# A change to a kernel

A Trainium2 kernel in Tile. Each change is traced through the code before it is run; then its result is given, and at the end why.

## The inputs

From the reference program:

~~~python
kernel_name = 'mk_adaln_d2_jaxref_r8_4f40ed'
~~~

The reference program's inputs, by name, type and shape:

~~~text
L0_attn_x: float32 [16, 512, 128]
L0_attn_w_attn: float32 [128, 384]
L0_attn_w_proj: float32 [128, 128]
L0_ffn_W_r: float32 [128, 128]
L0_ffn_W_k: float32 [128, 128]
L0_ffn_W_v: float32 [128, 128]
L0_ffn_mu_r: float32 [128]
L0_ffn_mu_k: float32 [128]
L0_c: float32 [16, 128]
L0_wmod: float32 [128, 768]
L1_attn_Wq: float32 [128, 128]
L1_attn_Wk: float32 [128, 128]
L1_attn_Wv: float32 [128, 128]
L1_attn_Wg: float32 [128, 128]
L1_attn_Wo: float32 [128, 128]
L1_attn_gn_w: float32 [128]
L1_attn_gn_b: float32 [128]
L1_ffn_Wqkv: float32 [384, 128]
L1_ffn_bqkv: float32 [384]
L1_ffn_Wo: float32 [128, 128]
L1_ffn_bo: float32 [128]
L1_ffn_g1: float32 [128]
L1_ffn_be1: float32 [128]
L1_ffn_g2: float32 [128]
L1_ffn_be2: float32 [128]
L1_ffn_Wg: float32 [8, 128]
L1_ffn_W1: float32 [8, 128, 512]
L1_ffn_b1: float32 [8, 512]
L1_ffn_W2: float32 [8, 512, 128]
L1_ffn_b2: float32 [8, 128]
L1_c: float32 [16, 128]
L1_wmod: float32 [128, 768]
~~~

## The kernel

This version passes the check below. Parts that the changes do not touch are left out, as marked.

~~~python
import math
from contextlib import ExitStack
import numpy as np
import concourse.bass as bass
import concourse.tile as tile
from concourse import mybir
from concourse._compat import with_exitstack
from concourse.masks import make_identity
F32 = mybir.dt.float32
BF16 = mybir.dt.bfloat16
U32, I32 = mybir.dt.uint32, mybir.dt.int32
AF = mybir.ActivationFunctionType
ALU = mybir.AluOpType
AX = mybir.AxisListType
P = 128
B, T, C = 16, 512, 128
NH, HD = 16, 8
MH, MD = 4, 32
NE, DF = 8, 512
NFC = DF // P
NBLK = 16
CH = 32
NCH = T // CH
NG = T // P
NC = P // CH
HV = HD + 1
RG, RH = 4, 4
# ... lines 28 to 33 stand in the diff
LN_EPS = 1e-5
# ... lines 35 to 51 stand in the diff
B_C1, B_WMOD1, B_Q, B_K, B_V, B_G, B_O, B_QKV, B_O2, B_GATE, B_END = np.cumsum(
# ... lines 53 to 62 stand in the diff
    c = np.zeros((P, K_END), f32)
    r = np.arange(P)
    c[:, K_BLK : K_BLK + P] = r[:, None] // HD == r[None, :] // HD
    c[:, K_OWN : K_OWN + RH * HV] = r[:, None] % RH == np.arange(RH * HV)[None, :] // HV
    c[:, K_HEAD : K_HEAD + RH] = r[:, None] % RH == np.arange(RH)[None, :]
    c[:, K_CAUSAL : K_CAUSAL + CH] = r[:, None] % CH <= np.arange(CH)[None, :]
    c[:, K_RANK : K_RANK + NE] = NE - np.arange(NE, dtype=f32)
    same = r[:, None] % DUO // B == r[None, :] % DUO // B
    c[:, K_MASK : K_MASK + P] = np.where(same, f32(0.0), f32(NEG))
    time = np.arange(T).reshape(NC, NG, CH).transpose(1, 0, 2).ravel()
    inv_freq = f32(1.0) / f32(10000.0) ** (np.arange(0, HD, 2, dtype=f32) / f32(HD))
    freqs = inv_freq[r % (RH * HD) // RH % (HD // 2)][:, None] * time.astype(f32)[None, :]
    head = r // (RH * HD) * RH + r % RH
    gamma = 1.0 - 2.0 ** (-5.0 - head.astype(np.float64))
    decay = gamma[:, None] ** (time.astype(np.float64) - T // 2)[None, :]
    for a, by in enumerate((decay * HD**-0.5, 1.0 / decay)):
        c[:, K_COS + a * T : K_COS + (a + 1) * T] = np.cos(freqs) * by
# ... lines 80 to 92 stand in the diff
def queued(chains, apart, width):
    chains, whole, running, begin, free = iter(chains), [], [], 0.0, 0.0
    until = dict.fromkeys("PVAG", 0.0)
    while True:
        while len(whole) < width and (steps := next(chains, None)) is not None:
            chain = Chain(steps, max(begin, free))
            whole.append(chain)
            running.append(chain)
            begin = chain.ready + apart
        if not running:
            return
        first = min(running, key=lambda chain: chain.ready)
        took = next(first.steps, None)
        if took is None:
            running.remove(first)
            if first.of is None:
# ... lines 109 to 118 stand in the diff
            running.remove(first)
            running += [Chain(steps, first.ready, first) for steps in took]
            continue
        for stage in took.split(";"):
            ends = [first.ready]
            for part in stage.split("|"):
                engine, us = part.lstrip("+")[0], float(part.lstrip("+")[1:])
                end = max(first.ready, until.get(engine, 0.0)) + us
                if engine in until:
                    until[engine] = end
# ... lines 129 to 145 stand in the diff
    mm = nc.tensor.matmul
    tt, ts = nc.vector.tensor_tensor, nc.vector.tensor_scalar
# ... lines 148 to 154 stand in the diff
    vec_sb = cp.tile([P, NVEC], F32, name="vec_sb")
    con = cp.tile([P, K_END], F32, name="con")
    wb_sb = cp.tile([P, B_END], F32, name="wb_sb")
    nc.scalar.dma_start(out=wa_sb, in_=wa)
    nc.scalar.dma_start(out=con, in_=const)
    nc.scalar.dma_start(out=vec_sb, in_=vec)
    nc.scalar.dma_start(out=wb_sb, in_=wb)
    blocks = ExitStack()
    wk = blocks.enter_context(tc.tile_pool(name="work", bufs=1))
    rp = blocks.enter_context(tc.tile_pool(name="rec", bufs=1))
    p1 = blocks.enter_context(tc.tile_pool(name="ps1", bufs=1, space=bass.MemoryType.PSUM))
    def bank_at(n):
        return p1.tile([P, T], F32, tag=f"bank{n}", name="bank")
    turn = [0]
# ... lines 169 to 171 left out
    def own(b, shape, tag, bufs=1):
        return wk.tile(shape, F32, tag=f"{tag}{b % WIDTH}", name=tag, bufs=bufs)
    def of_set(a, shape, tag):
        return wk.tile(shape, F32, tag=f"{tag}_{a}", name=tag, bufs=1)
    def work(tag, b, bufs=1):
        return own(b, [P, T], tag, bufs)
    free_values, free_sets, free_scores = list(range(NVAL)), list(range(NATT)), [0]
    free_banks = list(range(NBANK))
    def taken(free):
        while not free:
            yield "D0.5"
        return free.pop(0)
    held = {}
    def banks(n):
        while len(free_banks) < n:
            yield "D0.5"
        got = []
        for _ in range(n):
            at = free_banks.pop(0)
            t = bank_at(at)
            held[id(t)] = (at, t)
            got.append(t)
        return got
    def bank():
        (t,) = yield from banks(1)
        return t
    def back(*tiles):
        for t in tiles:
            free_banks.append(held.pop(id(t))[0])
# ... lines 201 to 204 left out
    X = {b: loaded(b) for b in range(WIDTH)}
    def wcol(sb, at, n=C):
        return sb[:, at : at + n]
    def v(i):
        return vec_sb[:, i : i + 1]
    def groups(t):
        return t.rearrange("p (g m) -> p g m", m=P)
    ident = cp.tile([P, P], F32, name="ident")
# ... lines 213 to 217 left out
    lneps = cp.tile([P, 1], F32, name="lneps")
    nc.gpsimd.memset(lneps, LN_EPS)
    eps4 = cp.tile([P, NG], F32, name="eps4")
    nc.gpsimd.memset(eps4, LN_EPS)
    power = cp.tile([P, NG], F32, name="power")
# ... lines 223 to 231 left out
    for n in range(NVAL):
# ... lines 233 to 241 left out
        v_rows.append(dp.tile([CH, NCH, NH * HV], F32, name=f"v_rows{n}"))
# ... lines 243 to 266 left out
    def modulation(sb, at_c, at_w, name):
# ... lines 268 to 271 left out
        ps = next_bank()
# ... lines 273 to 284 left out
        for i in (2, 5):
# ... lines 286 to 289 left out
            size = cp.tile([P, B], F32, name=f"{name}_a{i}")
            stt(size, g, -1.0, g, ALU.mult, ALU.max)
            stt(g, size, 0.25, sign, ALU.max, ALU.mult)
        return m
    mod0 = modulation(wa_sb, A_C0, A_WMOD0, "mod0")
    mod1 = modulation(wb_sb, B_C1, B_WMOD1, "mod1")
    gbe2 = cp.tile([P, B], F32, name="gbe2")
    ts(gbe2, mod1[:, 5, :], v(V_BE2), None, ALU.mult)
# ... lines 298 to 304 stand in the diff
        for n, m in enumerate(some):
            nc.tensor.transpose(ps[0:B, n * C : (n + 1) * C], m, ident)
        nc.vector.tensor_copy(
# ... lines 308 to 313 stand in the diff
    ts(wend[:, 2], wcol(wb_sb, B_O), 0.5, None, ALU.mult)
    def apart(group, inst):
        tc.declare_no_dep(inst, group=group, reason="rows of different tokens")
        tc.add_to_no_dep_group(group, inst)
    def normed(b, xn):
        st = own(b, [P, NG, 6], "st")
        mv = own(b, [P, NG, 2], "mv")
        for g in range(NG):
# ... lines 322 to 325 left out
        rs = own(b, [P, NG], "rs")
# ... lines 327 to 339 left out
    def turned(xn, b, m, i, dst, parts):
        ps = yield from bank()
        for g in range(NG):
            nc.tensor.transpose(parts(ps)[:, g], xn[:, g, :], ident)
        yield "P0.9"
        nc.scalar.activation(
            dst, ps, AF.Identity, bias=m[:, i, b : b + 1], scale=m[:, i + 1, b : b + 1]
        )
        back(ps)
        yield "A0.8"
    def norm(b, m, i, dst, parts):
# ... lines 351 to 370 stand in the diff
        return ch % NG * NC + ch // NG
    def by_token(ps, src, w):
        for g in range(NG):
            mm(
                groups(ps)[:, g, :],
                lhsT=groups(src)[:, g, :],
# ... lines 377 to 380 left out
    def spread_values(b, h, wv, a):
        vt, vh, vc, vr = values[a], v_heads[a], v_chunks[a], v_rows[a]
        v_ps = yield from bank()
# ... lines 384 to 390 left out
        rows = vt.rearrange("p g n k -> p g (n k)")
# ... lines 392 to 394 left out
        for c in range(NC):
            at = slice(c * CH, (c + 1) * CH)
# ... lines 397 to 403 left out
    def masked(a, k):
        t = of_set(a, [P, NCH, RH, CH], "kh")
        for n in range(RH):
            nc.scalar.activation(
# ... lines 408 to 410 left out
                scale=con[:, K_HEAD + n : K_HEAD + n + 1],
            )
        return t
    def attended(b, own_values, q, k):
        vh, vc = v_heads[own_values], v_chunks[own_values]
        own_set = yield from taken(free_sets)
        state, o_ps = states[own_set], []
# ... lines 418 to 581 left out
        o_ps, halves = yield from attended(b, own_values, *qk)
# ... lines 583 to 613 left out
        mm(k_ps, lhsT=wcol(wa_sb, A_K), rhs=xk, start=True, stop=True)
# ... lines 615 to 617 left out
        nc.scalar.activation(th, r_ps, AF.Tanh, scale=0.5)
# ... lines 619 to 662 left out
        nc.scalar.activation(gate, g_ps, AF.Tanh, scale=0.5)
# ... lines 664 to 667 left out
        o_ps, halves = yield from attended(b, own_values, *qk)
# ... lines 669 to 694 left out
    def router_weights():
# ... lines 696 to 720 left out
        for at, n, rhs in ((0, C, ident), (C, NE, wgc[:, 0, :])):
# ... lines 722 to 731 left out
        back(wo_ps, bo_ps)
        yield "V0.5"
    def both_layers(b):
        w = yield from linear_attention(b)
        yield from channel_mix(b, w)
        yield from retention(b, w)
        res, xn = work("ex", b), groups(work("q", b))
# ... lines 739 to 784 stand in the diff
        k_own.append(t)
# ... lines 786 to 791 stand in the diff
        return [t[:, 0 : 2 * CE].rearrange("p (g k) -> p g k", k=CE) for t in ps]
    def attention(i):
# ... lines 794 to 810 stand in the diff
        q = work("q")
        nc.scalar.activation(q, qk_ps[0], AF.Identity, bias=v(V_BQ))
        ko, ao = k_own[i % 2], att_own[i % 2]
        for n in range(MH):
            rows = slice(n * MD, (n + 1) * MD)
            src = duos(qk_ps[1])[rows]
            if n % 2:
                ts(ko[rows, :, n], src, vec_sb[rows, V_BK : V_BK + 1], None, ALU.add)
            else:
# ... lines 820 to 826 stand in the diff
                lhsT=groups(h)[:, g],
                rhs=w_end[:, 1],
                start=True,
                stop=True,
            )
        yield "P1.2|A2.1|V1.5"
# ... lines 833 to 842 stand in the diff
                mm(
                    s_ps[d * DUO : (d + 1) * DUO, g * P : (g + 1) * P],
                    lhsT=q[:, t0 : t0 + DUO],
                    rhs=ko[:, g * ND + d].rearrange("p n m -> p (n m)"),
                    start=True,
                    stop=True,
                )
        yield "A0.9|P1.9"
        sc = work("sc")
        stt(
            groups(sc),
            groups(s_ps),
            1.0 / math.sqrt(MD),
            mask.unsqueeze(1).to_broadcast([P, 4, P]),
# ... lines 857 to 863 stand in the diff
            duos(sc), duos(sc), top.unsqueeze(2).to_broadcast([P, MH * 4, DUO]), ALU.subtract
        )
# ... lines 866 to 872 stand in the diff
        nc.gpsimd.tensor_tensor(
            duos(sc), duos(sc), tot.unsqueeze(2).to_broadcast([P, MH * 4, DUO]), ALU.mult
        )
        yield "G1.1"
        att = work("att")
        nc.vector.transpose(att, sc)
        yield "V0.7"
        for d in range(ND):
# ... lines 881 to 887 stand in the diff
                    ot_ps[n * MD : (n + 1) * MD, g * P : (g + 1) * P],
                    lhsT=vt[:, g, n * MD : (n + 1) * MD],
                    rhs=ao[:, g * MH + n].rearrange("p d m -> p (d m)"),
                    start=True,
                    stop=True,
                )
# ... lines 894 to 901 stand in the diff
                lhsT=groups(o)[:, g],
                rhs=w_end[:, 0],
                start=True,
                stop=True,
            )
        yield "P1.2"
# ... lines 908 to 931 stand in the diff
            nc.vector.bn_stats(st[:, g, :], r[:, g, 0:C])
        for g in range(4):
            nc.vector.bn_aggr(mv[:, g, :], st[:, g, :])
        yield "V1.8"
        rs = small([P, 4], "r_rs")
        nc.gpsimd.tensor_tensor(rs, mv[:, :, 1], eps4, ALU.add)
        nc.gpsimd.tensor_tensor(rs, rs, power, ALU.pow)
        yield "G1.3"
# ... lines 940 to 955 stand in the diff
            r[:, :, C:],
            rs.unsqueeze(2).to_broadcast([P, 4, NE]),
            ALU.mult,
        )
        nc.vector.tensor_tensor(
            eq, eq, wgc[:, 1, :].unsqueeze(1).to_broadcast([P, 4, NE]), ALU.add
        )
        top = small([P, 4], "top4")
        nc.vector.tensor_reduce(top, eq, AX.X, ALU.max)
        yield "A1.6|V0.6"
        nc.vector.tensor_tensor(
            eq, eq, top.unsqueeze(2).to_broadcast([P, 4, NE]), ALU.is_equal
        )
        nc.vector.tensor_tensor(
            eq, eq, wcol(con, K_RANK, NE).unsqueeze(1).to_broadcast([P, 4, NE]), ALU.mult
        )
        first, hot = small([P, 4], "first"), small([P, 4, NE], "hot", BF16)
        nc.vector.tensor_reduce(first, eq, AX.X, ALU.max)
        yield "V0.6"
# ... lines 975 to 982 stand in the diff
        yield "P0.3"
# ... lines 984 to 990 stand in the diff
            cnt.rearrange("p e g -> p (e g)"),
            0.0,
            ALU.mult,
# ... lines 994 to 999 stand in the diff
            pos,
            pos_ps[:, 0 : 4 * NE].rearrange("p (g e) -> p g e", e=NE),
# ... lines 1002 to 1191 stand in the diff
                a_ps[:, a * P : (a + 1) * P],
                AF.Identity,
# ... lines 1194 to 1214 stand in the diff
    a = {name: np.asarray(value) for name, value in inputs.items()}
    def packed(*columns):
        return np.ascontiguousarray(np.concatenate(columns, axis=1))
    natural = np.arange(C).reshape(RG, RH, HD)
    by_i = natural.transpose(0, 2, 1).ravel()
# ... lines 1220 to 1243 left out
    vec = packed(
        *(
            a[name].reshape(-1, C).T
            for name in (
                "L0_ffn_mu_r",
                "L0_ffn_mu_k",
                "L1_attn_gn_w",
                "L1_attn_gn_b",
                "L1_ffn_bqkv",
                "L1_ffn_bo",
                "L1_ffn_g1",
# ... lines 1255 to 1270 stand in the diff
    )
    arrays = {
        "x": np.ascontiguousarray(a["L0_attn_x"]),
        "wa": wa,
        "wb": wb,
        "vec": vec,
        "wex": experts,
# ... lines 1278 to 1280 left out
    args = [
        nc.dram_tensor(
# ... lines 1283 to 1286 left out
    args.append(nc.dram_tensor("out_x", (B, T, C), F32, kind="ExternalOutput").ap())
# ... lines 1288 to 1293 left out
~~~

## The check

Each version is built for the chip and then run in the instruction-level simulator with its race detector on. The run must end, and the outputs must be finite and agree with the reference within bounds. A version can fail by a data race, a semaphore race, a deadlock, NaN or inf, wrong values, a read of memory that it has not written, or a refusal by the build. The simulator fills memory that was never written with NaN and refuses most reads of bytes that still belong to an earlier tile. Tile gives a tile its slot at its first write; tiles of one tag take their slots in the order in which the code first writes them, while other ready work may be reordered; a deadlock over slots is found when the kernel is built.

## Change 1, to the kernel above

~~~diff
--- before.py
+++ after.py
@@ -28,6 +28,7 @@
 GRP = 8
 DUO = 2 * B
 WIDTH = 4
+NTILE = 4
 NBANK = 6
 NVAL, NATT = 3, 2
 ND = P // DUO
@@ -35,17 +36,19 @@
 DEN_EPS = 1e-6
 NEG = -1e30
 TS = 2 * P
-NFULL = B * T // TS
-NSLOT = NFULL + NE - 1
-REGION = B * T
-R_X, R_G, R_RES, R_END = np.cumsum([0, C, C, C]).tolist()
-E_W1, E_W2, E_NB1, E_OUT, E_END = np.cumsum([0, DF, DF, NFC, 1]).tolist()
-NONE = 1e6
+REGION = B * T + TS
+SPARE = NE * REGION
+FIRST, PICKS = 5, 2
+NPAIR = (B * T // TS) - PICKS * (NBLK - FIRST + 1)
+NSLOT = NPAIR + NE - 1
+NPART = NPAIR * 2
+R_X, R_ID, R_G, R_RES, R_END = np.cumsum([0, C, 1, C, C]).tolist()
+E_W1, E_W2, E_B1, E_B2, E_END = np.cumsum([0, DF, DF, NFC, 1]).tolist()
+NONE = 1 << 20
 V_MUR, V_MUK, V_GNW, V_GNB, V_BQ, V_BK, V_BV, V_BO, V_G1, V_BE1, V_G2, V_BE2 = range(12)
-V_B2 = 12
-V_B1 = V_B2 + NE
-NVEC = V_B1 + NE * NFC
+NVEC = 12
 NMOD = 7
+NGATE = NMOD - 1
 A_C0, A_WMOD0, A_ATTN, A_PROJ, A_R, A_K, A_V, A_END = np.cumsum(
     [0, B, 6 * C, 3 * C, C, C, C, C]
 ).tolist()
@@ -53,10 +56,10 @@
     [0, B, 6 * C, C, C, C, C, C, 3 * C, C, NE]
 ).tolist()
 (
-    K_BLK, K_OWN, K_HEAD, K_CAUSAL, K_RANK, K_MASK, K_COS, K_SIN, K_TRI, K_TOK, K_ROW, K_FILL, K_REG,
-    K_EXP, K_END,
+    K_BLK, K_OWN, K_HEAD, K_CAUSAL, K_RANK, K_MASK, K_COS, K_SIN, K_TRI, K_TOK, K_SLOT, K_FILL, K_REG,
+    K_NEXT, K_TIE, K_EXP, K_END,
 ) = np.cumsum(
-    [0, P, RH * HV, RH, CH, NE, P, 2 * T, 2 * T, P, 8 * NBLK, 1, T * B // P, 2 * NE, 2 * NE]
+    [0, P, RH * HV, RH, CH, NE, P, 2 * T, 2 * T, P, 4 * NBLK, NSLOT, NPART, NE, 2 * NE, 2 * NE, 2 * NE]
 ).tolist()
 def constants():
     f32 = np.float32
@@ -80,13 +83,17 @@
         c[:, K_SIN + a * T : K_SIN + (a + 1) * T] = np.sin(freqs) * by
     c[:, K_TRI : K_TRI + P] = r[:, None] < r[None, :]
     group = np.arange(4 * NBLK)
-    c[:, K_TOK : K_TOK + 8 * NBLK : 2] = (r % B * T + r // B)[:, None] + GRP * group[None, :]
-    c[:, K_TOK + 1 : K_TOK + 8 * NBLK : 2] = r[:, None] + P * group[None, :]
-    c[:, K_ROW] = r
-    c[:, K_FILL : K_FILL + T * B // P] = P * np.arange(T * B // P)
-    c[:, K_REG : K_REG + 2 * NE] = REGION * (np.arange(2 * NE) % NE)
-    c[:, K_EXP : K_EXP + 2 * NE] = np.arange(2 * NE) % NE
+    c[:, K_TOK : K_TOK + 4 * NBLK] = (r % B * T + r // B)[:, None] + GRP * group[None, :]
+    c[:, K_SLOT : K_SLOT + NSLOT] = np.arange(NSLOT)
+    c[:, K_FILL : K_FILL + NPART] = P * np.arange(NPART)
+    place = np.arange(2 * NE)
+    c[:, K_REG : K_REG + NE] = REGION * np.arange(NE)
+    c[:, K_NEXT : K_NEXT + 2 * NE] = REGION * (place % NE) + TS * (place // NE)
+    c[:, K_TIE : K_TIE + 2 * NE] = place / (2 * NE)
+    c[:, K_EXP : K_EXP + 2 * NE] = place % NE
     return c
+class Begun(list):
+    pass
 class Chain:
     def __init__(self, steps, ready, of=None):
         self.steps, self.ready, self.of, self.parts = steps, ready, of, 0
@@ -109,10 +116,18 @@
                 assert first is whole.pop(0), "a chain's buffers are those of the one that ends first"
                 free = first.ready
                 continue
+            if first.of is first:
+                continue
             first.of.parts -= 1
             first.of.ready = max(first.of.ready, first.ready)
             if first.of.parts == 0:
                 running.append(first.of)
+            continue
+        if isinstance(took, Begun):
+            for steps in took:
+                chain = Chain(steps, first.ready)
+                chain.of = chain
+                running.append(chain)
             continue
         if not isinstance(took, str):
             first.parts = len(took)
@@ -129,17 +144,6 @@
                 if part[0] != "+":
                     ends.append(end)
             first.ready = max(ends) + 0.1
-def staggered(chains, apart):
-    chains, running, step = iter(chains), [], 0
-    while True:
-        if step % apart == 0 and (chain := next(chains, None)) is not None:
-            running.append(chain)
-        if not running:
-            return
-        for chain in list(running):
-            if next(chain, chain) is chain:
-                running.remove(chain)
-        step += 1
 @with_exitstack
 def tile_adaln(ctx: ExitStack, tc: tile.TileContext, x, wa, wb, vec, wex, const, out):
     nc = tc.nc
@@ -148,7 +152,8 @@
     stt = nc.vector.scalar_tensor_tensor
     cp = ctx.enter_context(tc.tile_pool(name="const", bufs=1))
     dp = ctx.enter_context(tc.tile_pool(name="dram", bufs=1, space=bass.MemoryType.DRAM))
-    token_rows = dp.tile([B * T, R_END], F32, name="token_rows")
+    res_rows = dp.tile([B * T, C], F32, name="res_rows")
+    sorted_rows = dp.tile([SPARE + TS, R_END], F32, name="sorted_rows")
     h_rows = dp.tile([B * T, C], F32, name="h_rows")
     mod_rows = dp.tile([B, NMOD * C], F32, name="mod_rows")
     wa_sb = cp.tile([P, A_END], F32, name="wa_sb")
@@ -298,7 +303,7 @@
     gg2 = cp.tile([P, B], F32, name="gg2")
     ts(gg2, mod1[:, 5, :], v(V_G2), None, ALU.mult)
     mod_sb = own(WIDTH - 1, [P, NMOD, C], "gated")[0:B]
-    of_entry = (mod0[:, 2], mod0[:, 5], mod1[:, 2], gbe2, gg2, mod1[:, 4], mod1[:, 3])
+    of_entry = (mod0[:, 2], mod0[:, 5], mod1[:, 2], gbe2, mod1[:, 4], mod1[:, 3], gg2)
     for n0 in (0, 4):
         ps = next_bank()
         some = of_entry[n0 : n0 + 4]
@@ -308,6 +313,9 @@
             mod_sb[:, n0 : n0 + len(some)].rearrange("s n c -> s (n c)"), ps[0:B, 0 : len(some) * C]
         )
     nc.sync.dma_start(out=mod_rows, in_=mod_sb.rearrange("s n c -> s (n c)"))
+    gain = cp.tile([P, C], F32, name="gain")
+    for n in range(GRP):
+        nc.sync.dma_start(out=gain[n * B : (n + 1) * B], in_=mod_rows[:, NGATE * C :])
     wend = cp.tile([P, 3, C], F32, name="wend")
     nc.vector.tensor_copy(wend[:, 0], wcol(wa_sb, A_PROJ))
     ts(wend[:, 1], wcol(wa_sb, A_V), 0.5, None, ALU.mult)
@@ -351,20 +359,16 @@
         xn = groups(work("q", b))
         yield from normed(b, xn)
         yield from turned(xn, b, m, i, dst, parts)
-    by_time = token_rows.rearrange("(g p s) k -> s p g k", s=B, p=P)
+    by_time = res_rows.rearrange("(g p s) k -> s p g k", s=B, p=P)
     def gated_weights(b):
         w = own(b, [P, NMOD, C], "gated")
         nc.sync.dma_start(
-            out=w.rearrange("p n c -> p (n c)"),
-            in_=mod_rows[b : b + 1, :].to_broadcast([P, NMOD * C]),
+            out=w[:, 0:NGATE].rearrange("p n c -> p (n c)"),
+            in_=mod_rows[b : b + 1, 0 : NGATE * C].to_broadcast([P, NGATE * C]),
         )
         return w
     def closing_weights(b, w):
         nc.gpsimd.tensor_tensor(w[:, 0:3], w[:, 0:3], wend, ALU.mult)
-        nc.sync.dma_start(
-            out=by_time[b, :, :, R_G:R_RES],
-            in_=w[:, 4:5].to_broadcast([P, NG, C]),
-        )
     def spread(t):
         return t.rearrange("p (g c s) -> p c g s", g=NG, c=NC)
     def at_chunk(ch):
@@ -739,46 +743,42 @@
         nc.gpsimd.tensor_tensor(
             groups(res), X[b], w[:, 3].unsqueeze(1).to_broadcast([P, NG, C]), ALU.add
         )
-        nc.sync.dma_start(out=by_time[b, :, :, R_RES:R_END], in_=groups(res))
+        nc.sync.dma_start(out=by_time[b], in_=groups(res))
         yield from normed(b, xn)
-        for n, op in ((5, ALU.mult), (6, ALU.add)):
+        for n, op in ((4, ALU.mult), (5, ALU.add)):
             nc.gpsimd.tensor_tensor(xn, xn, w[:, n : n + 1].to_broadcast([P, NG, C]), op)
         nc.sync.dma_start(out=h_rows.rearrange("(g p s) c -> s p g c", s=B, p=P)[b], in_=xn)
         if b == WIDTH:
             yield from router_weights()
     queued((both_layers(b) for b in range(B)), 10.0, WIDTH)
     blocks.close()
-    psum = ExitStack()
-    wk = psum.enter_context(tc.tile_pool(name="work2", bufs=2))
-    p1 = psum.enter_context(tc.tile_pool(name="ps1b", bufs=7, space=bass.MemoryType.PSUM))
-    def bank(b=0):
-        return p1.tile([P, T], F32, tag="bank", name="bank")
+    wk = ctx.enter_context(tc.tile_pool(name="work2", bufs=2))
+    tp = ctx.enter_context(tc.tile_pool(name="tiles", bufs=1))
+    p1 = ctx.enter_context(tc.tile_pool(name="ps1b", bufs=1, space=bass.MemoryType.PSUM))
+    free_banks[:] = range(8)
+    free_tiles = list(range(NTILE))
     def work(tag, bufs=2):
         return wk.tile([P, T], F32, tag=tag, name=tag, bufs=bufs)
-    def work2(tag, bufs=2):
-        return wk.tile([P, 2, T], F32, tag=tag, name=tag, bufs=bufs)
-    ep = ctx.enter_context(tc.tile_pool(name="experts", bufs=1, side="right"))
-    order = dp.tile([NE * REGION, 2], F32, name="order")
-    none = ep.tile([P, NE * REGION // P * 2], F32, name="none")
-    nc.gpsimd.memset(none, NONE)
-    nc.scalar.dma_start(out=order.rearrange("(p n) a -> p (n a)", p=P), in_=none)
-    by_group = token_rows.rearrange("(g p) k -> p g k", p=P)
+    def small(shape, tag, dtype=F32, bufs=2):
+        return wk.tile(shape, dtype, tag=tag, name=tag, bufs=bufs)
+    def table(shape, name, dtype=F32):
+        return wk.tile(shape, dtype, name=name, bufs=1)
+    by_group = res_rows.rearrange("(g p) k -> p g k", p=P)
     h_group = h_rows.rearrange("(g p) c -> p g c", p=P)
-    ex = ep.tile([P, NE, E_END], F32, name="ex")
-    nc.vector.tensor_scalar(
-        ex[:, :, E_NB1 : E_OUT],
-        vec_sb[:, V_B1 : V_B1 + NE * NFC].rearrange("p (e f) -> p e f", f=NFC),
-        -1.0,
-        None,
-        ALU.mult,
-    )
-    cnt = ep.tile([P, NE, 5], F32, name="cnt")
+    out_rows = out.rearrange("b t c -> (b t) c")
+    cnt = table([P, NE, 5], "cnt")
     nc.vector.tensor_copy(cnt[:, :, 0], wcol(con, K_REG, NE))
-    keep5 = ep.tile([P, NE, 5], F32, name="keep5")
+    keep5 = table([P, NE, 5], "keep5")
     nc.gpsimd.memset(keep5, 1.0)
     nc.gpsimd.memset(keep5[:, :, 0:1], 0.0)
-    few_ps = p1.tile([P, 2, 2 * P], F32, tag="few", name="few_ps", bufs=1)
-    k_own, att_own = [], []
+    blank = table([P, 2, R_END], "blank")
+    nc.gpsimd.memset(blank, 0.0)
+    nc.vector.memset(blank[:, :, R_ID:R_G].bitcast(U32), NONE)
+    blank_rows = lambda at: sorted_rows[at].rearrange("(p a) k -> p a k", a=2)
+    nc.sync.dma_start(out=blank_rows(slice(SPARE, SPARE + TS)), in_=blank)
+    next_row = table([1, 2, NE], "next_row")
+    nc.vector.tensor_copy(next_row.rearrange("p a e -> p (a e)"), con[0:1, K_NEXT : K_NEXT + 2 * NE])
+    k_own, att_own, rows_of = [], [], []
     for n in range(2):
         t = wk.tile([P, 4 * ND, MH, DUO], F32, name=f"k_own{n}", bufs=1)
         nc.gpsimd.memset(t, 0.0)
@@ -786,6 +786,10 @@
         t = wk.tile([P, 4 * MH, ND, DUO], F32, name=f"att_own{n}", bufs=1)
         nc.vector.memset(t, 0.0)
         att_own.append(t)
+    for n in range(3):
+        t = wk.tile([P, 4, R_END], F32, name=f"rows{n}", bufs=1)
+        nc.gpsimd.tensor_copy(t[:, :, R_G:R_RES], gain.unsqueeze(1).to_broadcast([P, 4, C]))
+        rows_of.append(t)
     def duos(t):
         return t.rearrange("p (n m) -> p n m", m=DUO)
     def halves(ps):
@@ -794,17 +798,18 @@
         res = wk.tile([P, 4, CE], F32, tag="res", name="res", bufs=7)
         nc.sync.dma_start(out=res[:, :, 0:C], in_=h_group[:, 4 * i : 4 * i + 4])
         yield "D3.0"
-        h_ps = bank()
+        h_ps = yield from bank()
         for g in range(4):
             nc.tensor.transpose(groups(h_ps)[:, g, :], res[:, g, 0:C], ident)
         yield "P0.7"
         h = work("hb", 3)
         nc.scalar.copy(h, h_ps)
+        back(h_ps)
         nc.gpsimd.tensor_tensor(
             res[:, :, 0:C], res[:, :, 0:C], b_end[:, 0:C].unsqueeze(1).to_broadcast([P, 4, C]), ALU.add
         )
         yield "A0.6|+G1.1"
-        qk_ps = [bank(), bank()]
+        qk_ps = yield from banks(2)
         for a in range(2):
             mm(qk_ps[a], lhsT=wcol(wb_sb, B_QKV + a * C), rhs=h, start=True, stop=True)
         yield "P1.9"
@@ -820,7 +825,8 @@
                 nc.scalar.activation(
                     ko[rows, :, n], src, AF.Identity, bias=vec_sb[rows, V_BK : V_BK + 1]
                 )
-        v_ps = [bank(), bank()]
+        back(*qk_ps)
+        v_ps = yield from banks(2)
         for g in range(4):
             mm(
                 halves(v_ps)[g // 2][:, g % 2],
@@ -833,10 +839,11 @@
         vt = wk.tile([P, 4, CE], F32, tag="vt", name="vt", bufs=3)
         for a, t in enumerate(halves(v_ps)):
             nc.scalar.copy(vt[:, 2 * a : 2 * a + 2], t)
+        back(*v_ps)
         nc.gpsimd.tensor_tensor(
             res[:, :, C:], vt[:, :, C:], b_end[:, C:].unsqueeze(1).to_broadcast([P, 4, NE]), ALU.add
         )
-        s_ps = bank()
+        s_ps = yield from bank()
         for g in range(4):
             for d in range(ND):
                 t0 = g * P + d * DUO
@@ -857,7 +864,8 @@
             ALU.mult,
             ALU.add,
         )
-        top = wk.tile([P, MH * 4], F32, tag="top", name="top")
+        back(s_ps)
+        top = small([P, MH * 4], "top")
         nc.vector.tensor_reduce(top, duos(sc), AX.X, ALU.max)
         yield "V1.4"
         nc.gpsimd.tensor_tensor(
@@ -866,7 +874,7 @@
         yield "G1.1"
         nc.scalar.activation(sc, sc, AF.Exp)
         yield "A0.7"
-        tot = wk.tile([P, MH * 4], F32, tag="tot", name="tot")
+        tot = small([P, MH * 4], "tot")
         nc.vector.tensor_reduce(tot, duos(sc), AX.X, ALU.add)
         nc.vector.reciprocal(tot, tot)
         yield "V1.0"
@@ -881,7 +889,7 @@
             rows = slice(d * DUO, (d + 1) * DUO)
             nc.scalar.copy(ao[rows, :, d], duos(att)[rows])
         yield "A2.6"
-        ot_ps = bank()
+        ot_ps = yield from bank()
         for g in range(4):
             for n in range(MH):
                 mm(
@@ -894,8 +902,9 @@
         yield "P1.7"
         o = work("o")
         nc.scalar.activation(o, ot_ps, AF.Identity, bias=v(V_BV))
+        back(ot_ps)
         yield "A0.7"
-        pr_ps = [bank(), bank()]
+        pr_ps = yield from banks(2)
         for g in range(4):
             mm(
                 halves(pr_ps)[g // 2][:, g % 2],
@@ -908,24 +917,13 @@
         for a, t in enumerate(halves(pr_ps)):
             both = slice(2 * a, 2 * a + 2)
             tt(res[:, both], t, res[:, both], ALU.add)
+        back(*pr_ps)
         yield "V0.9"
         return res
-    def small(shape, tag, dtype=F32):
-        return wk.tile(shape, dtype, tag=tag, name=tag)
-    def stats(pool, src, n, tag):
-        st = pool.tile([P, n, 6], F32, tag=tag + "_st", name="st", bufs=3)
-        mv = pool.tile([P, n, 2], F32, tag=tag + "_mv", name="mv", bufs=3)
-        for g in range(n):
-            nc.vector.bn_stats(st[:, g, :], src[:, g * C : (g + 1) * C])
-        for g in range(n):
-            nc.vector.bn_aggr(mv[:, g, :], st[:, g, :])
-        yield
-        rs = pool.tile([P, n], F32, tag=tag + "_rs", name="rs", bufs=3)
-        nc.scalar.activation(rs, mv[:, :, 1], AF.Sqrt, bias=lneps)
-        yield
-        nc.vector.reciprocal(rs, rs)
-        return mv, rs
+    counted, scattered, chosen = [], [], []
     def route(i, r):
+        row = rows_of[i % 3]
+        nc.sync.dma_start(out=row[:, :, R_RES:R_END], in_=by_group[:, 4 * i : 4 * i + 4])
         st = small([P, 4, 6], "r_st")
         mv = small([P, 4, 2], "r_mv")
         for g in range(4):
@@ -940,16 +938,14 @@
         off = small([P, 4], "r_off")
         stt(off, mv[:, :, 0], -1.0, rs, ALU.mult, ALU.mult)
         yield "V0.2"
-        row = work("row")
         for g in range(4):
             nc.scalar.activation(
-                groups(row)[:, g],
+                row[:, g, R_X:R_ID],
                 r[:, g, 0:C],
                 AF.Identity,
                 bias=off[:, g : g + 1],
                 scale=rs[:, g : g + 1],
             )
-        nc.sync.dma_start(out=by_group[:, 4 * i : 4 * i + 4, R_X:R_G], in_=groups(row))
         eq = small([P, 4, NE], "eq")
         nc.vector.tensor_tensor(
             eq,
@@ -975,8 +971,9 @@
         nc.vector.tensor_tensor(
             hot, eq, first.unsqueeze(2).to_broadcast([P, 4, NE]), ALU.is_equal
         )
-        yield "V0.3"
-        pos_ps = few_ps[:, i % 2]
+        nc.vector.tensor_copy(row[:, :, R_ID].bitcast(U32), con[:, K_TOK + 4 * i : K_TOK + 4 * i + 4])
+        yield "V0.4"
+        pos_ps = yield from bank()
         hot_f = hot.rearrange("p g e -> p (g e)")
         mm(pos_ps[:, 0 : 4 * NE], lhsT=tri, rhs=hot_f, start=True, stop=True)
         mm(pos_ps[:, 4 * NE : 8 * NE], lhsT=ones, rhs=hot_f, start=True, stop=True)
@@ -984,7 +981,7 @@
         nc.vector.tensor_copy(
             cnt[:, :, 1:5], pos_ps[:, 4 * NE : 8 * NE].rearrange("p (g e) -> p e g", e=NE)
         )
-        cum = small([P, NE, 5], "cum")
+        cum = small([P, NE, 5], "cum", bufs=4)
         nc.vector.tensor_tensor_scan(
             cum.rearrange("p e g -> p (e g)"),
             keep5.rearrange("p e g -> p (e g)"),
@@ -994,6 +991,7 @@
             ALU.add,
         )
         nc.vector.tensor_copy(cnt[:, :, 0], cum[:, :, 4])
+        counted.append(i)
         yield "V0.9"
         pos = small([P, 4, NE], "pos")
         nc.vector.tensor_tensor(
@@ -1002,190 +1000,185 @@
             cum[:, :, 0:4].rearrange("p e g -> p g e"),
             ALU.add,
         )
+        back(pos_ps)
         nc.vector.tensor_tensor(pos, pos, hot, ALU.mult)
         to = small([P, 4], "to")
         nc.vector.tensor_reduce(to, pos, AX.X, ALU.add)
-        idx = wk.tile([P, 4], U32, tag="idx", name="idx", bufs=8)
+        idx = small([P, 4], "idx", U32, bufs=4)
         nc.vector.tensor_copy(idx, to)
         yield "V0.7"
         for g in range(4):
             put = nc.gpsimd.indirect_dma_start(
-                out=order,
+                out=sorted_rows,
                 out_offset=bass.IndirectOffsetOnAxis(ap=idx[:, g : g + 1], axis=0),
-                in_=con[:, K_TOK + 2 * (4 * i + g) : K_TOK + 2 * (4 * i + g + 1)],
+                in_=row[:, g],
                 in_offset=None,
             )
-            apart("order", put.ins)
+            apart("rows", put.ins)
             yield "G1.2"
-    def attend_and_route(i):
-        if i == 4:
-            nc.sync.dma_start(out=ex[:, :, 0 : E_NB1], in_=wex)
-        r = yield from attention(i)
-        yield from route(i, r)
-    queued((attend_and_route(i) for i in range(NBLK)), 9.0, 7)
-    psum.close()
-    tp = ctx.enter_context(tc.tile_pool(name="tiles", bufs=1))
-    sp = ctx.enter_context(tc.tile_pool(name="ps", bufs=2, space=bass.MemoryType.PSUM))
-    def table(shape, name, dtype=F32):
-        return ep.tile(shape, dtype, name=name)
-    eo = sp.tile([P, NE], F32, tag="eo", name="eo", bufs=1)
-    for e in range(NE):
+        scattered.append(i)
+        return cum[:, :, 4]
+    def whole_tiles(upto):
+        key = small([1, 2, NE], "key")
+        tt(key, upto[0:1].unsqueeze(1).to_broadcast([1, 2, NE]), next_row, ALU.subtract)
+        key_f = key.rearrange("p a e -> p (a e)")
+        tt(key_f, key_f, con[0:1, K_TIE : K_TIE + 2 * NE], ALU.subtract)
+        best = small([1, 8], "best")
+        nc.vector.max(out=best, in_=key_f)
+        pick = small([1, PICKS, 2 * NE], "pick")
+        tt(
+            pick,
+            key_f.unsqueeze(1).to_broadcast([1, PICKS, 2 * NE]),
+            best[:, 0:PICKS].unsqueeze(2).to_broadcast([1, PICKS, 2 * NE]),
+            ALU.is_equal,
+        )
+        both = small([1, 2, PICKS, 2 * NE], "both")
+        for n, by in enumerate((next_row.rearrange("p a e -> p (a e)"), con[0:1, K_EXP : K_EXP + 2 * NE])):
+            tt(both[:, n], pick, by.unsqueeze(1).to_broadcast([1, PICKS, 2 * NE]), ALU.mult)
+        sums = small([1, 2 * PICKS], "sums")
+        nc.vector.tensor_reduce(sums, both.rearrange("p n j k -> p (n j) k"), AX.X, ALU.add)
+        picked = small([1, 2, PICKS], "picked", I32, bufs=4)
+        nc.vector.tensor_copy(picked.rearrange("p n j -> p (n j)"), sums)
+        used = small([1, NE], "used")
+        nc.vector.tensor_reduce(used, pick.rearrange("p j (a e) -> p e j a", e=NE), AX.XY, ALU.add)
+        stt(
+            next_row,
+            used.unsqueeze(1).to_broadcast([1, 2, NE]),
+            float(TS),
+            next_row,
+            ALU.mult,
+            ALU.add,
+        )
+        return picked
+    def slots(upto):
+        at = next_row[:, 0]
+        left = table([1, NE], "left")
+        tt(left, upto[0:1], at, ALU.subtract)
+        fill = table([1, NE, NPART], "fill")
+        tt(
+            fill,
+            left.unsqueeze(2).to_broadcast([1, NE, NPART]),
+            con[0:1, K_FILL : K_FILL + NPART].unsqueeze(1).to_broadcast([1, NE, NPART]),
+            ALU.is_gt,
+        )
+        pairs = table([1, 2, NE], "pairs")
+        nc.vector.tensor_reduce(pairs, fill.rearrange("p e (j a) -> p a e j", a=2), AX.X, ALU.add)
+        halves_of = table([1, 2, NE], "halves_of")
+        ts(halves_of[:, 0], pairs[:, 1], 2.0, None, ALU.mult)
+        tt(halves_of[:, 1], pairs[:, 0], pairs[:, 1], ALU.subtract)
+        upto_part = table([1, 2 * NE], "upto_part")
+        one16 = table([1, 2 * NE], "one16")
+        nc.vector.memset(one16, 1.0)
+        flat = halves_of.rearrange("p a e -> p (a e)")
+        nc.vector.tensor_tensor_scan(upto_part, one16, flat, 0.0, ALU.mult, ALU.add)
+        start = table([1, 2 * NE], "start")
+        tt(start, upto_part, flat, ALU.subtract)
+        base = table([1, 2, NE], "base")
+        for a in range(2):
+            stt(base[:, a], start[:, a * NE : (a + 1) * NE], -float(P), at, ALU.mult, ALU.add)
+        stt(base[:, 1], halves_of[:, 0], float(P), base[:, 1], ALU.mult, ALU.add)
+        slot_n = con[0:1, K_SLOT : K_SLOT + NSLOT]
+        unit = table([1, NSLOT], "unit")
+        most = table([1, 1], "most")
+        ts(most, upto_part[:, NE - 1 : NE], 0.5, float(NPAIR), ALU.mult, ALU.min)
+        stt(unit, slot_n, most, slot_n, ALU.min, ALU.add)
+        def all_slots(t):
+            return t.unsqueeze(1).to_broadcast([1, NSLOT, 2 * NE])
+        units = unit.unsqueeze(2).to_broadcast([1, NSLOT, 2 * NE])
+        ind, tmp = table([1, NSLOT, 2 * NE], "ind"), table([1, 2, NSLOT, 2 * NE], "tmp")
+        tt(ind, all_slots(start), units, ALU.is_le)
+        tt(tmp[:, 0], all_slots(upto_part), units, ALU.is_gt)
+        tt(ind, ind, tmp[:, 0], ALU.mult)
+        stt(tmp[:, 0], units, float(P), all_slots(base.rearrange("p a e -> p (a e)")), ALU.mult, ALU.add)
+        ts(tmp[:, 0], tmp[:, 0], -float(SPARE), None, ALU.add)
+        tt(tmp[:, 0], tmp[:, 0], ind, ALU.mult)
+        tt(tmp[:, 1], all_slots(con[0:1, K_EXP : K_EXP + 2 * NE]), ind, ALU.mult)
+        sums = table([1, 2, NSLOT], "slot_sums")
+        nc.vector.tensor_reduce(
+            sums.rearrange("p n s -> p (n s)"), tmp.rearrange("p n s k -> p (n s) k"), AX.X, ALU.add
+        )
+        ts(sums[:, 0], sums[:, 0], float(SPARE), None, ALU.add)
+        picked = table([1, 2, NSLOT], "slot_picked", I32)
+        nc.vector.tensor_copy(picked, sums)
+        return picked
+    def expert_tile(picked, at, parts):
+        n = parts * P
+        yield from taken(free_tiles)
+        row = nc.sync.value_load(picked[0:1, 0, at : at + 1], min_val=0, max_val=SPARE)
+        e = nc.sync.value_load(picked[0:1, 1, at : at + 1], min_val=0, max_val=NE - 1)
+        w = tp.tile([P, E_END], F32, tag="w", name="w", bufs=NTILE)
+        nc.sync.dma_start(out=w, in_=wex[bass.ds(e, 1)].rearrange("a p k -> p (a k)"))
+        x_in = tp.tile([P, 2, R_END], F32, tag="x_in", name="x_in", bufs=NTILE)
+        got = nc.sync.dma_start(
+            out=x_in[:, 0:parts],
+            in_=sorted_rows[bass.ds(row, n)].rearrange("(p a) k -> p a k", a=parts),
+        )
+        tc.add_to_no_dep_group("rows", got.ins)
+        yield "D4.0"
+        x_ps = yield from bank()
+        for a in range(parts):
+            nc.tensor.transpose(x_ps[:, a * P : (a + 1) * P], x_in[:, a, R_X:R_ID], ident)
+        yield "P0.4"
+        y = tp.tile([P, TS], F32, tag="y", name="y", bufs=NTILE)[:, 0:n]
+        nc.scalar.activation(y, x_ps[:, 0:n], AF.Identity, bias=v(V_BE1), scale=v(V_G1))
+        back(x_ps)
+        yield "A0.6"
+        hid = []
+        h_ps = yield from banks(2)
+        for d in range(2):
+            for f in range(2 * d, 2 * d + 2):
+                mm(
+                    h_ps[d][:, f % 2 * n : (f % 2 + 1) * n],
+                    lhsT=w[:, E_W1 + f * P : E_W1 + (f + 1) * P],
+                    rhs=y,
+                    start=True,
+                    stop=True,
+                )
+            yield "P1.0"
+        for f in range(NFC):
+            d, part = f // 2, slice(f % 2 * n, (f % 2 + 1) * n)
+            if f % 2 == 0:
+                hid.append(tp.tile([P, 2 * TS], F32, tag=f"hid{d}", name="hid", bufs=2))
+            b1 = w[:, E_B1 + f : E_B1 + f + 1]
+            if d:
+                nc.scalar.activation(hid[d][:, part], h_ps[d][:, part], AF.Relu, bias=b1)
+            else:
+                ts(hid[d][:, part], h_ps[d][:, part], b1, 0.0, ALU.add, ALU.max)
+        back(*h_ps)
+        yield "V0.7|A0.8"
+        o_ps = yield from bank()
         for f in range(NFC):
             mm(
-                eo[:, e : e + 1],
-                lhsT=ex[:, e, E_W2 + f * C : E_W2 + (f + 1) * C],
-                rhs=v(V_B1 + e * NFC + f),
+                o_ps[:, 0:n],
+                lhsT=w[:, E_W2 + f * C : E_W2 + (f + 1) * C],
+                rhs=hid[f // 2][:, f % 2 * n : (f % 2 + 1) * n],
                 start=f == 0,
                 stop=f == NFC - 1,
             )
-    for e in range(NE):
-        nc.scalar.activation(
-            ex[:, e, E_OUT:E_END],
-            eo[:, e : e + 1],
-            AF.Identity,
-            bias=vec_sb[:, V_B2 + e : V_B2 + e + 1],
-        )
-    count = table([P, NE], "count")
-    tt(count, cnt[:, :, 0], wcol(con, K_REG, NE), ALU.subtract)
-    nfill = T * B // P
-    fill = table([P, NE, nfill], "fill")
-    tt(
-        fill,
-        count.unsqueeze(2).to_broadcast([P, NE, nfill]),
-        wcol(con, K_FILL, nfill).unsqueeze(1).to_broadcast([P, NE, nfill]),
-        ALU.is_gt,
-    )
-    pairs = table([P, 2, NE], "pairs")
-    nc.vector.tensor_reduce(
-        pairs, fill.rearrange("p e (j a) -> p a e j", a=2), AX.X, ALU.add
-    )
-    halves_of = table([P, 2, NE], "halves_of")
-    ts(halves_of[:, 0], pairs[:, 1], 2.0, None, ALU.mult)
-    tt(halves_of[:, 1], pairs[:, 0], pairs[:, 1], ALU.subtract)
-    upto = table([P, 2 * NE], "upto")
-    one16 = table([P, 2 * NE], "one16")
-    nc.gpsimd.memset(one16, 1.0)
-    flat = halves_of.rearrange("p a e -> p (a e)")
-    nc.vector.tensor_tensor_scan(upto, one16, flat, 0.0, ALU.mult, ALU.add)
-    start = table([P, 2 * NE], "start")
-    tt(start, upto, flat, ALU.subtract)
-    slot_n = con[:, K_ROW : K_ROW + 1]
-    unit = table([P, 1], "unit")
-    ts(unit, upto[:, NE - 1 : NE], 0.5, float(NFULL), ALU.mult, ALU.min)
-    stt(unit, unit, slot_n, slot_n, ALU.min, ALU.add)
-    ind = table([P, 2 * NE], "ind")
-    ts(ind, start, unit, None, ALU.is_le)
-    tmp = table([P, 2 * NE], "tmp")
-    ts(tmp, upto, unit, None, ALU.is_gt)
-    tt(ind, ind, tmp, ALU.mult)
-    of_slot = table([P, 3], "of_slot")
-    base = table([P, 2 * NE], "base")
-    stt(base, wcol(con, K_REG, 2 * NE), 1.0 / P, start, ALU.mult, ALU.subtract)
-    tt(base[:, NE:], base[:, NE:], halves_of[:, 0], ALU.add)
-    ts(base, base, unit, None, ALU.add)
-    tt(tmp, ind, base, ALU.mult)
-    nc.vector.tensor_reduce(of_slot[:, 1:2], tmp, AX.X, ALU.add)
-    line = table([P, 2], "line", U32)
-    nc.vector.tensor_copy(line[:, 0:1], of_slot[:, 1:2])
-    ts(line[:, 1:2], of_slot[:, 1:2], 1.0, None, ALU.add)
-    listed = table([P, 2, 2 * P], "listed")
-    in_slot = (NSLOT, NFULL)
-    for a in range(2):
-        nc.gpsimd.indirect_dma_start(
-            out=listed[0 : in_slot[a], a],
-            out_offset=None,
-            in_=order.rearrange("(r n) a -> r (n a)", n=P),
-            in_offset=bass.IndirectOffsetOnAxis(ap=line[0 : in_slot[a], a : a + 1], axis=0),
-        )
-    tmp = table([P, 2 * NE], "tmp2")
-    tt(tmp, ind, wcol(con, K_EXP, 2 * NE), ALU.mult)
-    nc.vector.tensor_reduce(of_slot[:, 0:1], tmp, AX.X, ALU.add)
-    nc.vector.tensor_reduce(of_slot[:, 2:3], ind, AX.X, ALU.add)
-    unused = table([P, 1], "unused")
-    ts(unused, of_slot[:, 2:3], -NONE, NONE, ALU.mult, ALU.add)
-    turn_ps = sp.tile([P, 2, 2, TS], F32, tag="turn", name="turn_ps", bufs=1)
-    out_ps = sp.tile([P, 2, TS], F32, tag="out", name="out_ps", bufs=1)
-    put = table([P, 2, NSLOT], "put", U32)
-    take = table([P, 2, NSLOT], "take", U32)
-    for a in range(2):
-        n = in_slot[a]
-        ts(listed[0:n, a], listed[0:n, a], unused[0:n], None, ALU.max)
-        list_ps = turn_ps[:, a].rearrange("p b n -> p (b n)")[:, 0 : 2 * NSLOT]
-        for k in range(2):
-            nc.tensor.transpose(
-                list_ps[:, k * NSLOT : k * NSLOT + n],
-                listed[0:n, a].rearrange("p (m k) -> p k m", k=2)[:, k],
-                ident[0:n, 0:n],
-            )
-        ts(take[:, a, 0:n], list_ps[:, NSLOT : NSLOT + n], float(B * T - 1), None, ALU.min)
-        nc.vector.tensor_copy(put[:, a, 0:n], list_ps[:, 0:n])
-    e_ps = turn_ps[0:1, 0, 1, 0:P]
-    nc.tensor.transpose(e_ps, of_slot[:, 0:1], ident)
-    expert_i = table([1, P], "expert_i", I32)
-    nc.vector.tensor_copy(expert_i, e_ps)
-    out_rows = out.rearrange("b t c -> (b t) c")
-    def expert_tile(s):
-        parts = 2 if s < NFULL else 1
-        n = parts * P
-        x_in = tp.tile([P, 2, R_END], F32, tag="x_in", name="x_in", bufs=6)
-        for a in range(parts):
-            nc.gpsimd.indirect_dma_start(
-                out=x_in[:, a],
-                out_offset=None,
-                in_=token_rows,
-                in_offset=bass.IndirectOffsetOnAxis(ap=take[:, a, s : s + 1], axis=0),
-            )
-        yield
-        e = nc.scalar.value_load(expert_i[0:1, s : s + 1], min_val=0, max_val=NE - 1)
-        w = tp.tile([P, E_END], F32, tag="w", name="w", bufs=4)
-        nc.scalar.copy(w, ex[:, bass.ds(e, 1), :].rearrange("p a k -> p (a k)"))
-        yield
-        x_ps = turn_ps[:, 0, s % 2, 0:n]
-        for a in range(parts):
-            nc.tensor.transpose(x_ps[:, a * P : (a + 1) * P], x_in[:, a, R_X:R_G], ident)
-        yield
-        y = tp.tile([P, TS], F32, tag="y", name="y", bufs=4)[:, 0:n]
-        nc.scalar.activation(y, x_ps, AF.Identity, bias=v(V_BE1), scale=v(V_G1))
-        yield
-        h_ps = [sp.tile([P, 2, TS], F32, tag=f"h_ps{d}", name="h_ps")[:, :, 0:n] for d in range(2)]
-        for f in range(NFC):
-            mm(
-                h_ps[f // 2][:, f % 2],
-                lhsT=w[:, E_W1 + f * P : E_W1 + (f + 1) * P],
-                rhs=y,
-                start=True,
-                stop=True,
-            )
-        yield
-        hid = []
-        for d in range(2):
-            t = tp.tile([P, 2, TS], F32, tag=f"hid{d}", name="hid", bufs=3)[:, :, 0:n]
-            less = w[:, E_NB1 + 2 * d : E_NB1 + 2 * d + 2].unsqueeze(2).to_broadcast([P, 2, n])
-            tt(t, h_ps[d], less, ALU.max)
-            hid.append(t)
-        yield
-        o_ps = out_ps[:, s % 2, 0:n]
-        for f in range(NFC):
-            mm(
-                o_ps,
-                lhsT=w[:, E_W2 + f * C : E_W2 + (f + 1) * C],
-                rhs=hid[f // 2][:, f % 2],
-                start=f == 0,
-                stop=f == NFC - 1,
-            )
-        yield
-        acc = tp.tile([P, TS], F32, tag="acc", name="acc", bufs=3)[:, 0:n]
-        stt(acc, o_ps, w[:, E_OUT:E_END], y, ALU.add, ALU.add)
-        yield
-        a_ps = turn_ps[:, 1, s % 2, 0:n]
+        yield "P1.9"
+        acc = tp.tile([P, TS], F32, tag="acc", name="acc", bufs=2)[:, 0:n]
+        stt(acc, o_ps[:, 0:n], w[:, E_B2:E_END], y, ALU.add, ALU.add)
+        back(o_ps)
+        yield "V0.5"
+        a_ps = yield from bank()
         for a in range(parts):
             nc.tensor.transpose(a_ps[:, a * P : (a + 1) * P], acc[:, a * P : (a + 1) * P], ident)
-        yield
-        mv, rs = yield from stats(tp, a_ps, parts, "last")
-        off = tp.tile([P, 2], F32, tag="off", name="off", bufs=3)[:, 0:parts]
-        stt(off, mv[:, :, 0], -1.0, rs, ALU.mult, ALU.mult)
-        yield
-        z = tp.tile([P, 2, C], F32, tag="z", name="z", bufs=4)[:, 0:parts]
+        yield "P0.4"
+        st = tp.tile([P, 2, 6], F32, tag="l_st", name="l_st", bufs=3)
+        mv = tp.tile([P, 2, 2], F32, tag="l_mv", name="l_mv", bufs=3)
+        for a in range(parts):
+            nc.vector.bn_stats(st[:, a, :], a_ps[:, a * C : (a + 1) * C])
+        for a in range(parts):
+            nc.vector.bn_aggr(mv[:, a, :], st[:, a, :])
+        yield "V0.9"
+        rs = tp.tile([P, 2], F32, tag="l_rs", name="l_rs", bufs=3)[:, 0:parts]
+        nc.gpsimd.tensor_tensor(rs, mv[:, 0:parts, 1], eps4[:, 0:parts], ALU.add)
+        nc.gpsimd.tensor_tensor(rs, rs, power[:, 0:parts], ALU.pow)
+        yield "G1.3"
+        off = tp.tile([P, 2], F32, tag="l_off", name="l_off", bufs=3)[:, 0:parts]
+        stt(off, mv[:, 0:parts, 0], -1.0, rs, ALU.mult, ALU.mult)
+        yield "V0.2"
+        z = tp.tile([P, 2, C], F32, tag="z", name="z", bufs=NTILE)[:, 0:parts]
         for a in range(parts):
             nc.scalar.activation(
                 z[:, a],
@@ -1194,21 +1187,49 @@
                 bias=off[:, a : a + 1],
                 scale=rs[:, a : a + 1],
             )
-        yield
+        back(a_ps)
+        yield "A0.8"
         tt(z, z, x_in[:, 0:parts, R_G:R_RES], ALU.mult)
         tt(z, z, x_in[:, 0:parts, R_RES:R_END], ALU.add)
-        yield
+        yield "V0.9"
         for a in range(parts):
             sent = nc.gpsimd.indirect_dma_start(
                 out=out_rows,
-                out_offset=bass.IndirectOffsetOnAxis(ap=put[:, a, s : s + 1], axis=0),
+                out_offset=bass.IndirectOffsetOnAxis(
+                    ap=x_in[:, a, R_ID:R_G].bitcast(U32), axis=0
+                ),
                 in_=z[:, a],
                 in_offset=None,
                 bounds_check=B * T - 1,
                 oob_is_err=False,
             )
             apart("out", sent.ins)
-    staggered((expert_tile(s) for s in range(NSLOT)), 3)
+        free_tiles.append(0)
+        yield "G2.2"
+    def last_tiles(upto):
+        ends = table([1, NE], "ends", I32)
+        nc.vector.tensor_copy(ends, upto[0:1])
+        for e in range(NE):
+            end = nc.sync.value_load(ends[0:1, e : e + 1], min_val=0, max_val=SPARE - TS)
+            put = nc.sync.dma_start(out=blank_rows(bass.ds(end, TS)), in_=blank)
+            apart("rows", put.ins)
+        picked = slots(upto)
+        yield "V4.0"
+        yield Begun(expert_tile(picked, s, 2 if s < NPAIR else 1) for s in range(NSLOT))
+    def attend_and_route(i):
+        r = yield from attention(i)
+        upto = yield from route(i, r)
+        n = counted.index(i) + 1
+        while len(chosen) < n - 1 or not set(counted[:n]) <= set(scattered):
+            yield "D0.5"
+        chosen.append(i)
+        if n >= FIRST:
+            picked = whole_tiles(upto)
+            yield "V1.0"
+            yield Begun(expert_tile(picked, at, 2) for at in range(PICKS))
+        if n == NBLK:
+            yield from last_tiles(upto)
+    queued((attend_and_route(i) for i in range(NBLK)), 14.0, 7)
 def kernel(**inputs):
     import concourse.bacc as bacc
     from concourse.bass_utils import run_bass_kernel_spmd
@@ -1255,16 +1276,16 @@
                 "L1_ffn_be1",
                 "L1_ffn_g2",
                 "L1_ffn_be2",
-                "L1_ffn_b2",
-                "L1_ffn_b1",
             )
         )
     )
     experts = np.ascontiguousarray(
         np.concatenate(
             [
-                a["L1_ffn_W1"].transpose(1, 0, 2),
-                a["L1_ffn_W2"].reshape(NE, NFC, P, C).transpose(2, 0, 1, 3).reshape(P, NE, DF),
+                a["L1_ffn_W1"],
+                a["L1_ffn_W2"].reshape(NE, NFC, P, C).transpose(0, 2, 1, 3).reshape(NE, P, DF),
+                a["L1_ffn_b1"].reshape(NE, NFC, P).transpose(0, 2, 1),
+                a["L1_ffn_b2"].reshape(NE, C, 1),
             ],
             axis=2,
         )
~~~

### Trace

1. The diff, hunk by hunk.
 - Constants: `NTILE = 4`, `REGION = B*T + TS` = 8448, `SPARE` = 67584, `NPAIR` = 32 - 2*12 = 8, `NSLOT` = 15, `NPART` = 16. New row layout X, ID, G, RES (385 words) and new weight layout (1029 words).
 - `constants`: new K_ columns. `queued`: `Begun` chains. `staggered` goes.
 - DRAM: `res_rows` and `sorted_rows` replace `token_rows`. `gain` is added and `of_entry` is reordered.
 - Second phase: pools `work2`, `tiles`, `ps1b`. Banks come from `free_banks[:] = range(8)` through `bank`/`banks`/`back`. `rows_of` holds three tiles.
 - `route`: scatters whole rows. `whole_tiles` picks two 256-row tiles per block from the fifth on. `slots` and `last_tiles` handle the rest.
 - `expert_tile`: loads `w` and `x_in` by sync DMA with registers. Host packing changes.

2. Constant columns. There are 17 names and 17 list entries. Widths line up from the end: K_EXP, K_TIE and K_NEXT have 2*NE, K_REG has NE, K_FILL 16, K_SLOT 15, K_TOK 64. The weights: cumsum gives 0, 512, 1024, 1028, 1029. The host concatenates 512+512+4+1 on axis 2 of [NE, P, .], so they match.

3. Reordered gates. Entries 4 and 5 are now `mod1[:, 4]` and `mod1[:, 3]`, used with mult then add at w 4 and 5. Entry 6 is `gg2`, read by `mod_rows[:, NGATE * C :]`. Is column 6 of `w` read unwritten? Printed reads are w 0:3, 3, 4, 5; the load writes 0:6. `gain` partition p holds sample p % 16; `res_rows` row t*16+s in group form gives the same p % 16.

4. `queued`. A `Begun` chain has `of` set to itself, so at its end it is removed and `continue` follows, with no parts count. Could the assertion on `whole.pop(0)` fire? Counting order n gates choosing by `len(chosen) < n - 1`. From `FIRST` = 5 on, chain n then takes "V1.0"; chain n+1 takes its own V stage after `until["V"]`, hence ends later. Equal pipelines started 14 apart keep i in order. No reversal appears.

5. Banks. Closure `bank_at` reads `p1`, which is rebound to the new pool; eight tags of one 2 KiB bank fill PSUM exactly, and the old pool closed with `blocks.close()`. Does a chain hold a bank while asking for more? `back(h_ps)` precedes `banks(2)`, `back(*qk_ps)` precedes `v_ps`, `back(*h_ps)` precedes `o_ps`, `back(o_ps)` precedes `a_ps`. There is no hold-and-wait. Each `back` comes after the last traced reader, `back(a_ps)` after the z activations, `back(pos_ps)` after the add that reads it.

6. Slot cycle through `hid`. It has 2 buffers and up to 4 tiles. A third tile's relu traced before the first tile's `o_ps` matmul, with the first then taking the third's bank, would close a cycle if the second tile's `o_ps` matmul were stuck behind the third as well. With four tiles at once, PE stages of 1.0 give relu points about 1.0 apart, while a tile reaches `o_ps` about 0.9 after its relu. Own banks were just returned. The third therefore comes later than the first's matmul unless banks are all taken. Unlikely, not excluded by a line.

7. Are two whole tiles always there? At n = 5 there are 2560 rows over 8 experts. Residues are at most 8*255 = 2040, leaving 520, so at least three full tiles. Later blocks add 512 and remove 512, so the bound holds to n = 16. The table lists two places per expert, and three full tiles fill at least two places. Keys are the remainder minus place/16, distinct and exact in fp32. Place 0 of an expert always beats its place 1, so `next_row` plus 256*used is right, including both from one expert.

8. Row data before the load. The wait requires `set(counted[:n]) <= set(scattered)`; the append follows the fourth scatter. `got` is only added to group "rows" and not declared independent, so it keeps its dependencies on earlier scatters. Later scatters declare no dependence on the group, but their rows lie at or past the counted `upto`, disjoint from a whole tile. Completion is by semaphore, which the Trainium skill's DMA page names as the ordering available between DMAs.

9. `slots`. 2048 rows remain. Units: at most floor((2048+2040)/256) = 15 = NSLOT. Parts: at most floor((2048+1016)/128) = 23; 8 pairs plus 7 singles cover 23. For s < most, unit = 2s; else most + s. With most = 8, slot 8 gives part 16 and slot 14 gives part 22. Base is `at` - 128*start, plus 128*halves for the single column: correct. One expert with all 2048 rows fills 16 parts = NPART.

10. Unwritten reads. With most < 8, a single runs in a 256-row slot. It reads up to end+256, and `last_tiles` writes 256 blank rows at each `end`. Expert 7 at worst ends at 67328 = SPARE - TS, in bounds. Unused slots sum to zero and get SPARE, written by the first blank DMA; 67584+256 is the size of `sorted_rows`. Blank ids are 1<<20 as integers, above 8191, skipped by `bounds_check`. Zero rows give finite values.

11. Row contents. X by activation, ID by a converting copy into `.bitcast(U32)`, G once from `gain`, RES by DMA; all precede `in_=row[:, g]`. `rows_of[i % 3]` is persistent: would block i+3 overwrite before block i's scatters are traced? Starts are 14 apart, 42 for reuse, and the route stages total roughly 13 to 14. Contention stretches this, yet all chains queue alike. Untraced overlap looks improbable.

12. Buffers held long. `cum` and `picked` have 4 each. A later first write waits for earlier reads, but those reads need only `next_row` or the sync engine, none of the later tile: no cycle. `w`, `x_in`, `y`, `z` have 4, matched by `free_tiles`.

13. Operand rules. GpSimd ops touch `mv`, `rs`, `res`, `vt`, all SBUF. VectorE ops read one PSUM input each. `best` takes 16 values into 8. Two `h_ps` groups per bank use start twice, clearing bits only and with nothing accumulating afterwards. `o_ps` accumulates alone in its bank. `Relu(h + b1)` then `+ b2 + y` is the direct form.

14. Space. `ex` (about 33 KB) and `none` leave; `w` 16.5 KB, `x_in` 12.3 KB, rows 18.5 KB arrive. In the second phase the total is well below the limit. Register life on sync for the 15 last slots is not decided by printed lines.

15. Weighing. No certain fault was found. The riskiest new access is the dynamic read of `sorted_rows` beside running scatters, closed by the `scattered` wait and by `got` being added only. Residual risk is build-time slot or register trouble. The forecast is a pass.

Verdict before the run: it passes the check (chance of passing: 77 in 100).

### Result

The version passed the check.

## Why change 1 passed

A near version produced NaN or inf:

~~~text
NonfiniteError: sorted_rows_61 has 12800 nan elements, 12.987012987012985%
~~~

From that version to this one:

~~~diff
--- before.py
+++ after.py
@@ -772,8 +772,8 @@
     nc.gpsimd.memset(keep5, 1.0)
     nc.gpsimd.memset(keep5[:, :, 0:1], 0.0)
-    blank = table([P, 2, R_G], "blank")
+    blank = table([P, 2, R_END], "blank")
     nc.gpsimd.memset(blank, 0.0)
     nc.vector.memset(blank[:, :, R_ID:R_G].bitcast(U32), NONE)
-    blank_rows = lambda at: sorted_rows[at, 0:R_G].rearrange("(p a) k -> p a k", a=2)
+    blank_rows = lambda at: sorted_rows[at].rearrange("(p a) k -> p a k", a=2)
     nc.sync.dma_start(out=blank_rows(slice(SPARE, SPARE + TS)), in_=blank)
     next_row = table([1, 2, NE], "next_row")
~~~

Scattered rows fill every column of `sorted_rows`, but the tail after each expert's last row is written only by `blank_rows`. A partly filled tile still loads all `R_END` = 385 columns through `in_=sorted_rows[bass.ds(row, n)]`. This is the weakest place. It is held by `blank = table([P, 2, R_END], "blank")` and by the full-width `sorted_rows[at]`.

The near version blanked `0:R_G`, which is 129 columns, and left 385 - 129 = 256 columns of gain and residual unwritten. Its message fits exactly: 12800 / 0.12987 = 98560 = 256 x 385, one two-part load, and 12800 = 50 x 256, so 50 tail rows without G and RES. A tile of 206 real rows and 50 blank ones is likely. The 2048 remaining rows always use the eight two-part slots, so a wholly unused slot at `SPARE` is a one-part load and would have shown 128 x 256 = 32768 of 49280.

The deciding rule comes from the check's statement and the message: never-written memory is NaN, and the load of it is reported. The id `NONE` with `bounds_check=B * T - 1` skips those rows at the output, but it comes after the load. Whether the narrow version would give right outputs on a chip is not run; the code suggests that only discarded rows were affected.

The trace in hindsight. Step 10 decided it: it asks about unwritten reads and gives the tail of each expert 256 blank rows, inside bounds (8 x 8448 - 256 = 67328). It counted rows only and did not compare the blank's 385 columns with the load's 385, which is where the near version broke. Step 6 (`hid` slots), step 11 ("looks improbable") and step 14 ("well below the limit", register life on sync) rested on estimates. The pass settles that this build found no slot cycle and had room and registers, and that the check found no race. It settles nothing about the chip.

To carry over. When padding rows stand in for missing data in a DRAM table, compare both the rows and the columns the padding writes with those the later load reads, even if the padded rows are discarded at the output.
